# A change to a kernel

A Trainium2 kernel in raw Bass. Each change is traced through the code before it is run; then its result is given, and at the end why.

## The inputs

From the reference program:

~~~python
kernel_name = 'mk_adaln_ffn_d1_seqx_r4_e3c43f'
~~~

The reference program's inputs, by name, type and shape:

~~~text
x: float32 [16, 256, 512]
cond_2048: float32 [16, 512]
L0_cond_W_emb: float32 [512, 1024]
L0_cond_b_emb: float32 [1024]
L0_cond_g_norm: float32 [512]
L0_cond_W_qkv: float32 [512, 1536]
L0_cond_g_q: float32 [32]
L0_cond_g_k: float32 [32]
L0_cond_W_out: float32 [512, 512]
L0_ffn_w_fc: float32 [2048, 512]
L0_ffn_w_proj: float32 [512, 2048]
~~~

## The kernel

This version passes the check below. Parts that the changes do not touch are left out, as marked.

~~~python
from contextlib import ExitStack
import concourse.bass as bass
from concourse import mybir
F32 = mybir.dt.float32
F16 = mybir.dt.float16
BF16 = mybir.dt.bfloat16
ACT = mybir.ActivationFunctionType
ALU = mybir.AluOpType
AX = mybir.AxisListType.X
P = 128
B, N, D = 16, 256, 512
HEADS = 16
DH = D // HEADS
F = 4 * D
TT = N // P
KT = D // P
FT = F // P
HPG = P // DH
GROUPS = HEADS // HPG
QKV_W = 3 * D
EPS = 1e-6
LOGIT_SCALE = DH ** -0.5
UNITS = FT // 2
VW = DH + 1
MROW = 3 * DH
STACK_ROWS = MROW + 1
ROW_COPIES = 4
LO_Q, HI_Q, HI_K, LO_K = range(4)
V_SCALE = 16.0
WO_SCALE = 16.0
XN_SCALE = 16.0
XQ_SCALE = 16.0
WQ_SCALE = 64.0
QKV_SCALE = XQ_SCALE * WQ_SCALE
Y_SCALE = V_SCALE * WO_SCALE
HALVES = slice(0, D // 2), slice(D // 2, D)
PIECES = [(0, 0), (0, 1), (1, 0), (1, 1)]
MSX_UNIT, MAX_TURN_UNIT = 2, 5
MAX_BEFORE_LOW = [(8, 9, 10, 11), (), (12, 13), (14, 15), (), (), (), ()]
INPUT_LOW_UNIT = 1
BEHIND = 2
QKV = [[("qkv", n, k) for k in range(KT)] for n in range(4)]
V = [[("v", t, k) for k in range(KT)] for t in range(TT)]
PROJ0, PROJ1 = [[("proj", t, e) for e in range(UNITS)] for t in range(TT)]
FILLER = [QKV[1][0:2], QKV[1][2:4], PROJ1[0:2], PROJ1[2:4],
          PROJ1[4:5], QKV[2][0:2], QKV[2][2:4], PROJ1[5:6],
          QKV[3][0:2], QKV[3][2:4], PROJ1[6:7], PROJ1[7:8],
          V[0][0:2], PROJ0[0:2], V[0][2:3], V[0][3:4] + V[1][0:1]]
END = [HEADS - 2] + V[1][1:2] + [HEADS - 1] + V[1][2:4]
SQUARE_AT = {0: 0, 2: 1, 7: 2, 10: 3}
NORM_AT = {3: 0, 5: 1, 9: 2, 12: 3}
LAST_FILLER = {0: PROJ1[0:1], 1: PROJ1[1:2], 2: PROJ1[2:3], 3: PROJ1[3:4], 5: PROJ1[4:5], 6: PROJ1[5:6],
               7: PROJ1[6:7], 9: PROJ1[7:8], 10: PROJ0[0:1], 11: PROJ0[1:2], 12: PROJ0[2:3], 13: PROJ0[3:4],
               14: PROJ0[4:5]}
LAST_END = PROJ0[5:6]
LATE, TAIL_LATE = ((2, 4), (4, 5), (5, 8)), ((6, 7), (7, 8), (8, 8))
TAIL_FILLER = {0: PROJ1, 12: PROJ0[0:2]}
TAIL_SUMS = {5: (1,), 7: (2, 3, 4, 5, 6, 7)}
FIRST_FILLER = {1: QKV[1], 2: QKV[2], 3: QKV[3], 5: V[0], 7: V[1][0:2], 9: V[1][2:4]}
FIRST_V_AT = 9
SECOND_FILLER = {2: QKV[0][0:2], 3: QKV[0][2:4], 4: QKV[1][0:2], 5: QKV[1][2:4], 6: QKV[2][0:2], 7: QKV[2][2:4],
                 9: QKV[3][0:2], 10: QKV[3][2:4], 12: V[0][0:2], 14: V[0][2:3], 15: V[0][3:4] + V[1][0:1]}
SECOND_SQUARE_AT, SECOND_NORM_AT = {3: 0, 5: 1, 8: 2, 11: 3}, {4: 0, 7: 1, 10: 2, 13: 3}
SECOND_TURN_AT = {6: ("heads", 0), 7: ("piece", 0), 9: ("piece", 1), 10: ("heads", 1), 12: ("piece", 2),
                  14: ("heads", 2), 15: ("piece", 3)}
FIRST_SQUARE_AT, FIRST_NORM_AT = {0: 0, 1: 1, 3: 2, 5: 3}, {2: 0, 4: 1, 6: 2, 9: 3}
EARLY_RMS_AT = 3
FIRST_TURN_AT, FIRST_RMS_AT = {4: ("piece", 0), 6: ("piece", 1), 8: ("piece", 2), 10: ("piece", 3)}, 6
FIRST_MSX_AT, SECOND_MSX_AT = 5, 3
TURN_AT = {4: ("piece", 0), 6: ("heads", 0), 7: ("piece", 1), 8: ("rms", 0), 10: ("heads", 1),
           11: ("piece", 2), 12: ("stats", 0), 13: ("piece", 3), 15: ("heads", 2)}
FOLD_AT, SECOND_RMS_AT, RS2_AT, STAT_AT, OUT1_AT = 10, 3, 12, 14, 15
HSQ_UNIT = {2: 0, 4: 1, 6: 2}
HSQ_AT = {2: (3,), 4: (4,), 5: (5,), 8: (6,), 9: (7,)}
SUMS_BEFORE = {0: [("h", n) for n in range(1, UNITS)] + [("q", 1)], 7: [("q", n) for n in range(2, 6)],
               10: [("q", n) for n in range(6, 8)]}
SUMS_AFTER_LOW = 3
SCALE_AT, SECOND_SCALE_AT = {1: (0,), 2: (1,), 3: (2,), 4: (3,)}, {12: (0, 1), 13: (2, 3)}
MAGIC = 1.5 * 2.0 ** 23
WO_LOW_AT, G_K_AT = 2, 3
FC_ABS_AT = {1: 0, 3: 1, 5: 2, 7: 3}
PROJ_ABS_AT, PROJ_ABS_ORDER = {12: 0, 14: 1}, (0, 1, 3, 2)
DVE_ROUND_AT = {1: (0, 1), 4: (1, 0), 6: (1, 1), 9: (1, 2), 10: (1, 3)}
DVE_ROUNDS = [DVE_ROUND_AT[h] for h in sorted(DVE_ROUND_AT)]
POOL_ROUNDS = (2, 3, 0)
FC_CUT_AT = {3: 0, 5: 1}
SIGN_AT = {6: (1, 0), 8: (1, 1), 10: (1, 2), 12: (1, 3)}
SIGNS = [(0, 2), (0, 3)] + [SIGN_AT[h] for h in sorted(SIGN_AT)]
WQ_LOW_UNIT, WQ_LOW_AT = {0: (0, 0, KT), 2: (1, 0, KT // 2)}, {1: (1, KT // 2, KT), 2: (2, 0, KT)}
WQ_LOW_DONE = (1, 3, 4)
COLSUM_AT = {8: 0, 10: 1, 12: 2, 14: 3}
def place(h):
    return h % HPG * GROUPS + h // HPG
def nth(b, per, k):
    return b * per + k
def tile_no(t):
    return TT - t
def live(b):
    return b is not None and not (isinstance(b, int) and b < 0)
def stages(i):
    if not isinstance(i, int):
        return i - 2, i - 1, i, i + 1, i + 2
    return tuple(b if 0 <= b < B else None for b in range(i - 2, i + 3))
def first(b):
    return isinstance(b, int) and b == 0
def filler(i, h):
    if isinstance(i, int) and i == 0:
        return SECOND_FILLER.get(h, [])
    if isinstance(i, int) and i < 0:
        return FIRST_FILLER.get(h, [])
    if isinstance(i, int) and i == B - 1:
        return LAST_FILLER.get(h, [])
    if isinstance(i, int) and i == B:
        return TAIL_FILLER.get(h, [])
    return FILLER[h]
def last(b):
    return isinstance(b, int) and b == B - 1
def early(b):
    return isinstance(b, int) and b < 1
def held(b):
    return isinstance(b, int) and b == 1
def square_at(b):
    return FIRST_SQUARE_AT if first(b) else SECOND_SQUARE_AT if held(b) else SQUARE_AT
def turn_at(i):
    if isinstance(i, int) and i == -1:
        return FIRST_TURN_AT
    return SECOND_TURN_AT if isinstance(i, int) and i == 0 else TURN_AT
def rms_at(i):
    return FIRST_RMS_AT if i == -1 else SECOND_RMS_AT if i == 0 else None
def scale_at(i):
    return SECOND_SCALE_AT if i == 0 else SCALE_AT
def norm_at(b):
    return FIRST_NORM_AT if first(b) else SECOND_NORM_AT if held(b) else NORM_AT
def turn_uses(i):
    _, ffn, att, qkv, pre = stages(i)
    runs = {"y": ffn, "stats": ffn, "max": att, "heads": att, "piece": qkv, "rms": pre}
    if pre is not None and not early(pre):
        runs["rms"] = None
    uses = [("y", 0), ("y", 1), ("max", 0)] + [turn_at(i)[slot] for slot in sorted(turn_at(i))] + [("heads", 3)]
    return [use for use in uses if runs[use[0]] is not None]
FULL = len(turn_uses(1))
def turn_base(i):
    if isinstance(i, int):
        return sum(len(turn_uses(j)) for j in range(-2, i))
    return (i - 1) * FULL + turn_base(1)
def turn(i, use):
    return turn_base(i) + turn_uses(i if isinstance(i, int) else 1).index(use)
def adaln_ffn_kernel(nc, x, xT, condT, w_emb, b_emb, g_norm, g_qk, w_qkv, w_out, w_fcT, w_projT, out):
    with ExitStack() as ctx:
        def sb(name, shape, dt=F32):
            return ctx.enter_context(nc.sbuf_tensor(name, shape, dt))
        def bank(name):
            return ctx.enter_context(nc.psum_tensor(name, [P, 512], F32))
        def sem(name):
            return ctx.enter_context(nc.semaphore(name))
        wq_hi = sb("wq_hi", [P, KT, QKV_W], F16)
        wq_lo = sb("wq_lo", [P, KT, QKV_W], F16)
        wo_hi = sb("wo_hi", [P, KT, D], F16)
        wo_lo = sb("wo_lo", [P, KT, D], F16)
        fc_t = sb("fc_t", [P, KT, F], F16)
        proj_t = sb("proj_t", [P, FT, D], F16)
        ident = sb("ident", [P, P])
        ones = sb("ones", [P, P])
        ones16 = sb("ones16", [P, P], F16)
        half = sb("half", [P, HEADS])
        cond_sb = sb("cond_sb", [P, KT, B])
        bemb_sb = sb("bemb_sb", [P, 2 * KT])
        gn_sb = sb("gn_sb", [P, KT])
        gqk_sb = sb("gqk_sb", [P, 2])
        g_k = sb("g_k", [P, 1])
        mod_a = sb("mod_a", [P, KT, B])
        mod_s = sb("mod_s", [P, KT, B])
        cur_a = sb("cur_a", [P, KT])
        cur_s = sb("cur_s", [P, KT])
        parts = sb("parts", [P, 2, 4])
        total = sb("total", [P, 4])
        gam = sb("gam", [P, 2])
        den = sb("den", [P, 2])
        inv = sb("inv", [P, 2])
        magic = sb("magic", [P, 1])
        unmagic = sb("unmagic", [P, 1])
        g_fc16 = sb("g_fc16", [P, 1])
        g_inv = sb("g_inv", [P, 1])
        g_both = sb("g_both", [P, 1])
        colsum = sb("colsum", [P, D])
        xT_sb = sb("xT_sb", [P, KT, N])
        xtok = sb("xtok", [P, TT, D])
        xres = sb("xres", [P, TT, D])
        junk = sb("junk", [P, D], BF16)
        ssx = sb("ssx", [P, TT])
        msx = sb("msx", [P, TT])
        rx = sb("rx", [P, TT])
        rx_row = nc.dram_tensor("rx_row", (P, TT), F32).ap()
        rx_all = sb("rx_all", [P, N])
        xn_hi = sb("xn_hi", [P, KT, N], F16)
        xn_lo = sb("xn_lo", [P, KT, N], F16)
        sq = sb("sq", [P, 2, HEADS, DH + 1])
        ssq = sb("ssq", [P, 2, HEADS])
        rqk = sb("rqk", [P, 2, HEADS])
        qkn = sb("qkn", [P, 2, D])
        qkT = sb("qkT", [P, GROUPS, 4, N], F16)
        stk = sb("stk", [P, HEADS, 2, N], F16)
        v_hi = sb("v_hi", [P, TT, HEADS, VW], F16)
        v_lo = sb("v_lo", [P, TT, HEADS, DH], F16)
        rowmax = sb("rowmax", [P, TT, HEADS])
        mrow = sb("mrow", [P, N], F16)
        p_hi = sb("p_hi", [P, BEHIND + 1, TT, N], F16)
        p_lo = sb("p_lo", [P, BEHIND + 1, TT, N], F16)
        rden = sb("rden", [P, TT, HPG])
        o_sb = sb("o_sb", [P, 2, TT, P])
        oT_hi = sb("oT_hi", [P, GROUPS, N], F16)
        oT_lo = sb("oT_lo", [P, GROUPS, N], F16)
        bn = sb("bn", [P, TT, 6])
        mv = sb("mv", [P, TT, 2])
        var1 = sb("var1", [P, TT])
        rs1 = sb("rs1", [P, TT])
        nb1 = sb("nb1", [P, TT])
        xn1 = sb("xn1", [P, TT, D])
        yT_hi = sb("yT_hi", [P, KT, N], F16)
        yT_lo = sb("yT_lo", [P, KT, N], F16)
        hg = sb("hg", [P, UNITS, 512])
        hq = sb("hq", [P, UNITS, 512])
        hs = sb("hs", [P, 2, UNITS, 512], F16)
        acc = sb("acc", [P, 2, 512])
        accf = sb("accf", [P, 2, N])
        st = sb("st", [P, 2, TT])
        st_sum = sb("st_sum", [P, 2 * TT])
        st2 = sb("st2", [P, TT])
        var2 = sb("var2", [P, TT])
        rs2 = sb("rs2", [P, TT])
        c1 = sb("c1", [P, TT])
        c2 = sb("c2", [P, TT])
        c12 = sb("c12", [P, 1])
        neg_c2 = sb("neg_c2", [P, 1])
        res = sb("res", [P, D])
        u = xT_sb
        emb_raw = stk[:, :, :, :].rearrange("p h a n -> p (h a n)").bitcast(F32)
        fc_raw = fc_t[:, :, :].rearrange("p k n -> p (k n)").bitcast(F32)
        hs_raw = hs[:, :, :, :].rearrange("p a u n -> p (a u n)").bitcast(F32)
        proj_raw = proj_t[:, :, :].rearrange("p k n -> p (k n)").bitcast(F32)
        hg_raw = hg[:, :, :].rearrange("p u n -> p (u n)")
        hq_raw = hq[:, :, :].rearrange("p u n -> p (u n)")
        wq_raw = [fc_raw[:, 0:F], fc_raw[:, F:2 * F], hs_raw[:, 0:F]]
        wo_raw = fc_raw[:, 0:F]
        ffn_raw = [[proj_raw[:, 0:F], proj_raw[:, F:2 * F], hs_raw[:, F:2 * F], hg_raw[:, 0:F]],
                   [hq_raw[:, 0:F], hq_raw[:, F:2 * F], hs_raw[:, 0:F], hg_raw[:, F:2 * F]]]
        QB = [bank("QA"), bank("QB")]
        T = bank("T")
        FB = [bank("F0"), bank("F1")]
        SB = [bank("SA"), bank("SB")]
        PV = bank("PV")
        MB = [[FB[1], PV, QB[0], QB[1]]] * 2 + [[SB[0], PV, QB[0], QB[1]]] * 2
        MB_FIRST = [[FB[1], PV, QB[0], QB[1]], [FB[0], T, SB[0], SB[1]]] * 2
        ld_cond = sem("ld_cond")
        ld_const = sem("ld_const")
        ld_gqk = sem("ld_gqk")
        ld_emb = [sem(f"ld_emb{k}") for k in range(KT)]
        ld_wq = [sem(f"ld_wq{w}") for w in range(3)]
        ld_wo = sem("ld_wo")
        ld_fc = [sem(f"ld_fc{k}") for k in range(4)]
        ld_proj = [sem(f"ld_proj{k}") for k in range(4)]
        ld_xT = sem("ld_xT")
        ld_xtok = sem("ld_xtok")
        ld_xres = sem("ld_xres")
        ld_row = sem("ld_row")
        ld_all = sem("ld_all")
        ld_last = sem("ld_last")
        dma_m = sem("dma_m")
        dma_stk = [sem(f"dma_stk{j}") for j in range(HPG)]
        st_out = sem("st_out")
        c_id = sem("c_id")
        c_row = sem("c_row")
        c_ones16 = sem("c_ones16")
        c_pool = sem("c_pool")
        emb_done = sem("emb_done")
        emb_copied = sem("emb_copied")
        emb_turned = sem("emb_turned")
        s_bemb = sem("s_bemb")
        s_mod = sem("s_mod")
        s_gk = sem("s_gk")
        ld_ones = sem("ld_ones")
        wq_h = sem("wq_h")
        wq_l = sem("wq_l")
        fc_round = sem("fc_round")
        wo_i = sem("wo_i")
        wo_h = sem("wo_h")
        s_abs = sem("s_abs")
        s_tot = sem("s_tot")
        s_gam = sem("s_gam")
        s_thr = sem("s_thr")
        s_dround = sem("s_dround")
# ... lines 292 to 351 left out
        def run(iteration, qkv_weights, first_weights, last_weights):
            iteration(-2)
            qkv_weights()
            iteration(-1)
            first_weights()
            iteration(0)
            last_weights()
            for i in range(1, B + 2):
                iteration(i)
        def wait_scaled(engine, b):
            if early(b):
                engine.wait_ge(unturned, turn(b - 2, ("rms", 0)) + 1)
            else:
                engine.wait_ge(u_r, nth(b, KT, KT) - 1)
        def piece_bank(b, n):
            if held(b) and n == 2:
                return FB[1]
            return SB[n - 2] if first(b) and n >= 2 else QB[n % 2]
        def maxima_bank(b, g, j):
            return (MB_FIRST if first(b) else MB)[g][j]
        def score_banks(b):
            return SB + QB if last(b) else SB
        def score_bank(b, h):
            if first(b) and h in (2, 3):
                return FB[h - 2]
            banks = score_banks(b)
            return banks[h % len(banks)]
        def score_before(b, h):
            return h - 4 if first(b) and h < 6 else h - len(score_banks(b))
        def proj_bank(b, t, cols):
            return QB[0] if last(b) and t == 0 and cols == HALVES[1] else FB[t]
        def y_bank(b, t):
            return (PV if last(b) else FB[1]) if t else T
        def residue(b):
            return xtok if last(b) else xres
        def ternary_rows(w, k):
            return fc_t[:, k, :] if w == 0 else proj_t[:, 4 * k:4 * k + 4, :].rearrange("p k n -> p (k n)")
        def nothing():
            pass
        C_POOL = 7
# ... lines 392 to 401 left out
            def fc_weights(ks):
                for k in ks:
                    sp.dma_start(ffn_raw[0][k], w_fcT[k * P:(k + 1) * P, :]).then_inc(ld_fc[k], 16)
            def proj_weights(ks):
                for k in ks:
                    if k == 2:
                        sp.wait_ge(wq_l, WQ_LOW_DONE[2])
                    sp.dma_start(ffn_raw[1][k].rearrange("p (k n) -> p k n", k=KT),
                                 w_projT[k * KT * P:(k + 1) * KT * P, :].rearrange("(k p) n -> p k n", p=P)
                                 ).then_inc(ld_proj[k], 16)
            def input_tokens(b):
                if live(b - 1):
                    sp.wait_ge(ssx_r, nth(b - 1, TT, TT))
                sp.dma_start(xtok[:, :, :], x_t[b]).then_inc(ld_xtok, 16)
            def store_rms(b):
                sp.wait_ge(rx_r, nth(b, 1, 1))
                sp.dma_start(rx_row, rx[:, :]).then_inc(ld_row, 16)
            def spread_rms(b):
                sp.wait_ge(ld_row, nth(b, 16, 0))
                sp.dma_start(rx_all[:, :], rx_row.rearrange("p t -> (p t)").partition_broadcast(P)).then_inc(ld_all, 16)
            def maxima_row(i, att):
                sp.wait_ge(unturned, turn(i, ("max", 0)) + 1)
                sp.dma_start(stk[MROW:MROW + 1, :, 0, :], mrow[0:HEADS, :]).then_inc(dma_m, 16)
# ... lines 425 to 533 left out
                def rms(b):
                    pool.wait_ge(msx_r, nth(b, 1, 1))
                    pool.tensor_tensor(rx[:, :], msx[:, :], half[:, 0:TT], ALU.pow).then_inc(rx_r, 1)
                def add_h(n):
                    pool.wait_ge(gelu_r, nth(ffn, UNITS, n + 1))
                    if n > 1:
                        pool.wait_ge(sumh_r, nth(ffn, UNITS - 1, n - 1))
                    pool.tensor_tensor(acc[:, 0, :], hg[:, 0, :] if n == 1 else acc[:, 0, :], hg[:, n, :], ALU.add
                                       ).then_inc(sumh_r, 1)
                def add_q(n):
                    pool.wait_ge(hsq_r, nth(ffn, UNITS, n + 1))
                    if n > 1:
                        pool.wait_ge(sumq_r, nth(ffn, UNITS - 1, n - 1))
                    pool.tensor_tensor(acc[:, 1, :], hq[:, 0, :] if n == 1 else acc[:, 1, :], hq[:, n, :], ALU.add
                                       ).then_inc(sumq_r, 1)
# ... lines 549 to 577 left out
        def _(pe):
            def keep_busy(bank, count):
                for _ in range(count):
                    pe.matmul(bank[:, :], ones16[:, :], ones16[:, 0:1].to_broadcast([P, 512]), start=True, stop=True)
# ... lines 582 to 599 left out
            def weight_sums(w):
                pe.wait_ge(s_abs, 4 * (w + 1))
                pe.matmul(FB[w][:, 0:4], ones[:, :], parts[:, w, :], start=True, stop=True).then_inc(s_tot, 1)
            def column_sums(c):
                pe.wait_ge(s_sign, SIGNS.index((1, c)) + 1)
                for k in range(4 * c, 4 * c + 4):
                    mm = pe.matmul(FB[0][:, :], ones16[:, :], proj_t[:, k, :], start=(k == 0), stop=(k == FT - 1))
                if c == 3:
                    mm.then_inc(s_cs, 1)
            def split_mm(dst, x_hi, x_lo, w_hi, w_lo, first, last):
                pe.matmul(dst, x_hi, w_hi, start=first, stop=False)
                pe.matmul(dst, x_hi, w_lo, start=False, stop=False)
                return pe.matmul(dst, x_lo, w_hi, start=False, stop=last)
            def qkv_mm(dst, t, n, k):
                return split_mm(dst, xn_hi[:, k, t * P:(t + 1) * P], xn_lo[:, k, t * P:(t + 1) * P],
                                wq_hi[:, k, n * D:(n + 1) * D], wq_lo[:, k, n * D:(n + 1) * D],
                                k == 0, k == KT - 1)
# ... lines 617 to 620 left out
                def low_input():
                    for k in range(KT):
                        pe.wait_ge(xlo_r, k + 1)
                        mm = pe.matmul(dst, xn_lo[:, k, rows], wq_hi[:, k, cols], start=False,
                                       stop=(n == 0 and k == KT - 1))
                    return mm
                def low_weight():
                    pe.wait_ge(wq_l, WQ_LOW_DONE[w] - w)
                    for k in range(KT):
                        if k == KT // 2:
                            pe.wait_ge(wq_l, WQ_LOW_DONE[w])
                        mm = pe.matmul(dst, xn_hi[:, k, rows], wq_lo[:, k, cols], start=False,
                                       stop=(n == 1 and k == KT - 1))
                    return mm
# ... lines 635 to 649 left out
            def iteration(i):
                late, ffn, att, qkv, pre = stages(i)
                def open_turn(use):
                    before = turn(i, use)
                    if not (isinstance(before, int) and before == 0):
                        pe.wait_ge(unturned, before)
                def value_proj(t, k):
                    if k == 0 and first(qkv):
                        pe.wait_ge(wq_l, WQ_LOW_DONE[2])
                    if k == 0:
                        pe.wait_ge(qkn_r, nth(qkv, 4, (1 if first(qkv) else 3) + t))
                    mm = qkv_mm(QB[t][:, :], t, 2, k)
                    if k == KT - 1:
                        mm.then_inc(vproj_done, 1)
# ... lines 664 to 676 left out
                def y_turn(t):
                    pe.wait_ge(xn1_r, nth(ffn, TT, t + 1))
                    if t == 0:
                        open_turn(("y", 0))
                    elif att is not None:
                        pe.wait_ge(max_r, nth(att, HEADS, HPG + 1))
                    else:
                        pe.wait_ge(o_r, nth(ffn, GROUPS, GROUPS))
                    for k in range(KT):
                        mm = pe.transpose(y_bank(ffn, t)[:, k * P:(k + 1) * P], xn1[:, t, k * P:(k + 1) * P], ident[:, :])
                    mm.then_inc(turned, 1)
# ... lines 688 to 747 left out
                def heads_turn(g):
                    pe.wait_ge(o_r, nth(att, GROUPS, g + 1))
                    open_turn(("heads", g))
                    for t in range(TT):
                        mm = pe.transpose(T[:, t * P:(t + 1) * P], o_sb[:, g % 2, t, :], ident[:, :])
                    mm.then_inc(turned, 1)
# ... lines 754 to 803 left out
                def late_units(part):
                    if last(late):
                        if part == 0:
                            for cols in HALVES:
                                for e in range(2, UNITS):
                                    second(late, 0, e, cols)
                    elif late is not None:
                        for e in range(*(TAIL_LATE if last(ffn) else LATE)[part]):
                            second(late, 0, e)
                def up(n, cols):
                    for m in range(2):
                        dst = FB[(n + 1) % 2][:, m * N + cols.start:m * N + cols.stop]
                        for k in range(KT):
                            w = fc_t[:, k, (2 * n + m) * P:(2 * n + m + 1) * P]
                            pe.matmul(dst, w, yT_hi[:, k, cols], start=(k == 0), stop=False)
                            mm = pe.matmul(dst, w, yT_lo[:, k, cols], start=False, stop=(k == KT - 1))
                    return mm
# ... lines 821 to 866 left out
                for h in range(HEADS):
# ... lines 868 to 888 left out
                    if isinstance(i, int) and i == -1 and h == FIRST_V_AT:
                        weight_sums(0)
                    if isinstance(i, int) and i == 0 and h in COLSUM_AT:
                        column_sums(COLSUM_AT[h])
                    kind, n = turn_at(i).get(h, (None, 0))
                    if kind == "piece" and qkv is not None:
# ... lines 895 to 929 left out
        def _(act):
            def qkv_weights(ws):
                for w in ws:
                    act.wait_ge(ld_wq[w], 16)
                    act.activation(wq_hi[:, :, w * D:(w + 1) * D], wq_raw[w].rearrange("p (k n) -> p k n", k=KT),
                                   ACT.Identity, scale=WQ_SCALE).then_inc(wq_h, 1)
            def magnitudes(w, k):
                done = 4 * w + (PROJ_ABS_ORDER.index(k) if w else k)
                act.wait_ge((ld_fc, ld_proj)[w][k], 16)
                if done:
                    act.wait_ge(s_abs, done)
                act.activation(acc[:, :, :].rearrange("p s n -> p (s n)").bitcast(BF16), ffn_raw[w][k], ACT.Abs,
                               accum_out=parts[:, w, k:k + 1]).then_inc(s_abs, 1)
            def signs(w, k):
                if (w, k) in DVE_ROUNDS:
                    act.wait_ge(s_dround, DVE_ROUNDS.index((w, k)) + 1)
                else:
                    act.wait_ge(fc_round, POOL_ROUNDS.index(k) + 1)
                if w:
                    act.wait_ge(s_fcut, k // 2 + 1)
                act.activation(ternary_rows(w, k), ffn_raw[w][k], ACT.Sign, bias=unmagic[:, 0:1]).then_inc(s_sign, 1)
            def input_hi(b):
                act.wait_ge(cur_s_r, nth(b, 1, 1))
                if live(b - 1):
                    act.wait_ge(vproj_done, nth(b - 1, TT, TT))
                wait_scaled(act, b)
                for k in range(KT):
                    act.activation(xn_hi[:, k, :], u[:, k, :], ACT.Identity, bias=cur_s[:, k:k + 1]
                                   ).then_inc(xhi_r, 1)
            def input_squares(b):
                act.wait_ge(ld_xtok, nth(b, 16, 16))
                if live(b - 1):
                    act.wait_ge(msx_r, nth(b - 1, 1, 1))
                for t in range(TT):
                    if t or live(b - 1):
                        act.wait_ge(ssx_r, nth(b, TT, t) if t else nth(b - 1, TT, TT))
                    act.activation(junk[:, :], xtok[:, t, :], ACT.Square, accum_out=ssx[:, t:t + 1]
                                   ).then_inc(ssx_r, 1)
            def iteration(i):
# ... lines 969 to 973 left out
                def normed(t):
                    act.wait_ge(nb1_r, nth(ffn, TT, t + 1))
                    act.activation(xn1[:, t, :], SB[t][:, :], ACT.Identity, bias=nb1[:, t:t + 1],
                                   scale=rs1[:, t:t + 1]).then_inc(xn1_r, 1)
                def y_hi(t):
                    act.wait_ge(turned, turn(i, ("y", t)) + 1)
                    if live(ffn - 1) and t == 0:
                        act.wait_ge(fc_done, nth(ffn - 1, UNITS, UNITS))
                    act.activation(yT_hi[:, :, t * P:(t + 1) * P], y_bank(ffn, t)[:, :].rearrange("p (k n) -> p k n", k=KT),
                                   ACT.Copy).then_inc(yhi_r, 1)
# ... lines 984 to 1023 left out
                for h in range(HEADS):
# ... lines 1025 to 1071 left out
                    if kind == "heads" and att is not None:
                        heads_hi(i, att, n)
                    if isinstance(i, int) and i == 0 and h in SIGN_AT:
                        signs(*SIGN_AT[h])
                if qkv is not None and not first(qkv):
                    value_hi(qkv, 0)
# ... lines 1078 to 1081 left out
            def square_hidden(b, n):
                if live(b - 1) and n == 0:
                    act.wait_ge(sumq_r, nth(b - 1, UNITS - 1, UNITS - 1))
                act.activation(hq[:, n, :], hg[:, n, :], ACT.Square).then_inc(hsq_r, 1)
            def value_hi(b, t):
                act.wait_ge(vproj_done, nth(b, TT, t + 1))
                if live(b - 1):
                    act.wait_ge(pv_done, nth(b - 1, HEADS, HEADS))
                act.activation(v_hi[:, t, :, 0:DH], QB[t][:, :].rearrange("p (h d) -> p h d", h=HEADS),
                               ACT.Copy, scale=V_SCALE / QKV_SCALE).then_inc(vhi_r, 1)
            def heads_hi(i, att, g):
                act.wait_ge(turned, turn(i, ("heads", g)) + 1)
                if live(att - 1) and g == 0:
                    act.wait_ge(y_done, nth(att - 1, TT, TT))
                act.activation(oT_hi[:, g, :], T[:, 0:N], ACT.Copy).then_inc(ohi_r, 1)
# ... lines 1097 to 1099 left out
        def _(dve):
# ... lines 1101 to 1103 left out
            def mean_square(b):
                dve.wait_ge(ssx_r, nth(b, TT, TT))
                dve.tensor_scalar(msx[:, :], ssx[:, :], 1.0 / D, EPS, ALU.mult, ALU.add).then_inc(msx_r, 1)
# ... lines 1107 to 1118 left out
            def wq_low(w, k0, k1):
                dve.wait_ge(wq_h, w + 1)
                rows, cols = slice(k0, k1), slice(w * D, (w + 1) * D)
                dve.scalar_tensor_tensor(wq_lo[:, rows, cols],
                                         wq_raw[w].rearrange("p (k n) -> p k n", k=KT)[:, rows, :], WQ_SCALE,
                                         wq_hi[:, rows, cols], ALU.mult, ALU.subtract).then_inc(wq_l, 1)
            def dve_round(w, k):
                dve.wait_ge(s_thr, 2 * (w + 1))
                dve.wait_ge(s_abs, 4 * w + 4)
                dve.tensor_scalar(ffn_raw[w][k], ffn_raw[w][k], inv[:, w:w + 1], MAGIC, ALU.mult, ALU.add
                                  ).then_inc(s_dround, 1)
            def fc_cut(k):
                dst = ternary_rows(0, k)
                if k == 0:
                    dve.wait_ge(wo_h, 2)
                if k == 0:
                    dve.wait_ge(fc_round, POOL_ROUNDS.index(0) + 1)
                else:
                    dve.wait_ge(s_dround, DVE_ROUNDS.index((0, 1)) + 1)
                dve.tensor_scalar(dst, ffn_raw[0][k], MAGIC, 1.0, ALU.subtract, ALU.min).then_inc(s_cut, 1)
                dve.wait_ge(s_cut, k + 1)
                dve.tensor_scalar(dst, dst, -1.0, None, ALU.max).then_inc(s_fcut, 1)
            def inverse(w):
                dve.tensor_scalar(den[:, w:w + 1], gam[:, w:w + 1], EPS, None, ALU.add).then_inc(s_thr, 1)
                dve.wait_ge(s_thr, 2 * w + 1)
                dve.reciprocal(inv[:, w:w + 1], den[:, w:w + 1]).then_inc(s_thr, 1)
            def out_weights_lo():
                dve.wait_ge(wo_h, 1)
                dve.scalar_tensor_tensor(wo_lo[:, :, :].rearrange("p k n -> p (k n)"), wo_raw, WO_SCALE,
                                         wo_hi[:, :, :].rearrange("p k n -> p (k n)"), ALU.mult, ALU.subtract
                                         ).then_inc(wo_h, 1)
            def proj_magnitude():
                dve.wait_ge(s_tot, 2)
                dve.tensor_reduce(gam[:, 1:2], FB[1][:, 0:4], AX, ALU.add).then_inc(s_gam, 1)
                dve.wait_ge(s_gam, 2)
                dve.tensor_scalar(gam[:, 1:2], gam[:, 1:2], 1.0 / (D * F), None, ALU.mult).then_inc(s_gam, 1)
                dve.wait_ge(s_gam, 3)
                inverse(1)
                dve.tensor_scalar(g_fc16[:, :], gam[:, 0:1], 1.0 / XN_SCALE, None, ALU.mult).then_inc(s_gam, 1)
                dve.reciprocal(g_inv[:, :], gam[:, 0:1]).then_inc(s_gam, 1)
                dve.scalar_tensor_tensor(g_both[:, :], gam[:, 0:1], -1.0, gam[:, 1:2], ALU.mult, ALU.mult
                                         ).then_inc(s_gam, 1)
            def last_weights():
                dve.wait_ge(s_gam, 6)
            def input_lo(b, k):
                if k == 0:
                    dve.wait_ge(cur_s_r, nth(b, 1, 1))
                dve.wait_ge(xhi_r, nth(b, KT, k + 1))
                dve.scalar_tensor_tensor(xn_lo[:, k, :], u[:, k, :], cur_s[:, k:k + 1], xn_hi[:, k, :],
                                         ALU.add, ALU.subtract).then_inc(xlo_r, 1)
            def value_lo(b, t):
                dve.wait_ge(vhi_r, nth(b, TT, t + 1))
                dve.scalar_tensor_tensor(v_lo[:, t, :, :], QB[t][:, :].rearrange("p (h d) -> p h d", h=HEADS),
                                         V_SCALE / QKV_SCALE, v_hi[:, t, :, 0:DH], ALU.mult, ALU.subtract).then_inc(vlo_r, 1)
            def row_max(att, k):
                g, j = k // HPG, k % HPG
                if j == 0:
                    dve.wait_ge(max_done, nth(att, GROUPS, g + 1))
                col = j * GROUPS + g
                dve.tensor_reduce(rowmax[:, :, col:col + 1].rearrange("p t o -> p (t o)"),
                                  maxima_bank(att, g, j)[:, :].rearrange("p (t n) -> p t n", t=TT), AX, ALU.max
                                  ).then_inc(max_r, 1)
            def norm_stats(b, t):
                dve.wait_ge(y_done, nth(b, TT, t + 1))
                dve.bn_stats(bn[:, t, :], SB[t][:, :]).then_inc(bn_r, 1)
                dve.wait_ge(c_pool, C_POOL)
                dve.wait_ge(bn_r, nth(b, TT, t + 1))
                dve.bn_aggr(mv[:, t, :], bn[:, t, :]).then_inc(mv_r, 1)
                dve.wait_ge(mv_r, nth(b, TT, t + 1))
                dve.tensor_scalar(var1[:, t:t + 1], mv[:, t, 1:2], 1.0 / XN_SCALE ** 2,
                                  EPS * (Y_SCALE / XN_SCALE) ** 2, ALU.mult, ALU.add).then_inc(var1_r, 1)
            def norm_bias(b, t):
                dve.wait_ge(rs1_r, nth(b, TT, t + 1))
                dve.scalar_tensor_tensor(nb1[:, t:t + 1], mv[:, t, 0:1], -1.0, rs1[:, t:t + 1],
                                         ALU.mult, ALU.mult).then_inc(nb1_r, 1)
            def y_lo(i, b, t):
                half_y = slice(t * P, (t + 1) * P)
                dve.wait_ge(yhi_r, nth(b, TT, t + 1))
                dve.tensor_tensor(yT_lo[:, :, half_y], y_bank(b, t)[:, :].rearrange("p (k n) -> p k n", k=KT),
                                  yT_hi[:, :, half_y], ALU.subtract).then_inc(unturned, 1)
            def heads_out(att, g):
                dve.wait_ge(pv_done, nth(att, HEADS, HPG * (g + 1)))
                pv = PV[:, 0:TT * HPG * VW].rearrange("p (t j w) -> p t j w", t=TT, j=HPG)
                if g or live(att - 1):
                    dve.wait_ge(o_r, nth(att, GROUPS, g) if g else nth(att - 1, GROUPS, GROUPS))
                dve.reciprocal(rden[:, :, :], pv[:, :, :, DH]).then_inc(rden_r, 1)
                dve.wait_ge(rden_r, nth(att, GROUPS, g + 1))
                dve.tensor_tensor(o_sb[:, g % 2, :, :].rearrange("p t (j d) -> p t j d", j=HPG), pv[:, :, :, 0:DH],
                                  rden[:, :, :].unsqueeze(3).to_broadcast([P, TT, HPG, DH]), ALU.mult
                                  ).then_inc(o_r, 1)
            def heads_lo(att, g):
                dve.wait_ge(ohi_r, nth(att, GROUPS, g + 1))
                dve.tensor_tensor(oT_lo[:, g, :], T[:, 0:N], oT_hi[:, g, :], ALU.subtract).then_inc(unturned, 1)
            def result(b, t):
                dve.wait_ge(proj_done, nth(b, TT, tile_no(t)))
                if t:
                    dve.wait_ge(c_r, nth(b, 2, 2))
                if t == 0 or live(b - 1):
                    dve.wait_ge(out_r, nth(b, TT, 1) if t == 0 else nth(b - 1, TT, TT))
                dve.scalar_tensor_tensor(res[:, :], colsum[:, :], c1[:, t:t + 1], FB[t][:, :],
                                         ALU.mult, ALU.subtract).then_inc(res_r, 1)
            def residual(b, t):
                dve.wait_ge(res_r, nth(b, TT, tile_no(t)))
                if t and last(b):
                    dve.wait_ge(ld_last, 16)
                elif t:
                    dve.wait_ge(ld_xres, nth(b, 16, 16))
                dve.scalar_tensor_tensor(residue(b)[:, t, :], res[:, :], c2[:, t:t + 1], residue(b)[:, t, :],
                                         ALU.mult, ALU.add).then_inc(out_r, 1)
            def last_result(b):
                dve.wait_ge(c_r, nth(b, 2, 2))
                dve.tensor_tensor(c12[:, :], c1[:, 0:1], c2[:, 0:1], ALU.mult).then_inc(c12_r, 1)
                dve.tensor_scalar(neg_c2[:, :], c2[:, 0:1], -1.0, None, ALU.mult).then_inc(c12_r, 1)
                dve.wait_ge(c12_r, 2)
                dve.scalar_tensor_tensor(residue(b)[:, 0, :], colsum[:, :], c12[:, 0:1], residue(b)[:, 0, :],
                                         ALU.mult, ALU.add).then_inc(c12_r, 1)
                dve.wait_ge(c12_r, 3)
                for n, cols in enumerate(HALVES):
                    dve.wait_ge(proj_done, nth(b, TT, 2 + n))
                    dve.scalar_tensor_tensor(residue(b)[:, 0, cols], proj_bank(b, 0, cols)[:, cols], neg_c2[:, 0:1],
                                             residue(b)[:, 0, cols], ALU.mult, ALU.add).then_inc(out_r, 1)
            def add_squares(b, n):
                dve.wait_ge(hsq_r, nth(b, UNITS, n + 1))
                if n > 1:
                    dve.wait_ge(sumq_r, nth(b, UNITS - 1, n - 1))
                else:
                    dve.wait_ge(fold_r, nth(b - 1, 1, 1))
                dve.tensor_tensor(acc[:, 1, :], hq[:, 0, :] if n == 1 else acc[:, 1, :], hq[:, n, :], ALU.add
                                  ).then_inc(sumq_r, 1)
            def input_shift(b):
                if live(b - 1):
                    dve.wait_ge(xlo_r, nth(b - 1, KT, KT))
                dve.tensor_scalar(cur_s[:, :], mod_s[:, :, bass.ds(b, 1)].rearrange("p k o -> p (k o)"),
                                  XQ_SCALE, None, ALU.mult).then_inc(cur_s_r, 1)
            def input_gain(b):
                if live(b - 1):
                    wait_scaled(dve, b - 1)
                dve.tensor_scalar(cur_a[:, :], mod_a[:, :, bass.ds(b, 1)].rearrange("p k o -> p (k o)"),
                                  XQ_SCALE, None, ALU.mult).then_inc(cur_a_r, 1)
            def scale_input(b, k):
                rx_by_t = rx_all[:, :].rearrange("q (p t) -> q t p", t=TT)
                if k == 0:
                    dve.wait_ge(ld_all, nth(b, 16, 0))
                    dve.wait_ge(cur_a_r, nth(b, 1, 1))
                    dve.wait_ge(ld_xT, nth(b, 16, 16))
                by_t = xT_sb[:, k, :].rearrange("q (t p) -> q t p", t=TT)
                dve.scalar_tensor_tensor(by_t, by_t, cur_a[:, k:k + 1], rx_by_t, ALU.mult, ALU.mult).then_inc(u_r, 1)
            def iteration(i):
# ... lines 1267 to 1271 left out
                def maxes(ks):
                    if att is not None:
                        for k in ks:
                            row_max(att, k)
# ... lines 1276 to 1332 left out
                for h in range(HEADS):
# ... lines 1334 to 1348 left out
                    if isinstance(i, int) and i == -1 and h in WQ_LOW_AT:
                        wq_low(*WQ_LOW_AT[h])
                    if isinstance(i, int) and i == -1 and h == G_K_AT:
                        dve.wait_ge(ld_gqk, 16)
                        dve.tensor_tensor(g_k[:, :], gqk_sb[:, 0:1], gqk_sb[:, 1:2], ALU.mult).then_inc(s_gk, 1)
# ... lines 1354 to 1416 left out
                    if h == STAT_AT and ffn is not None:
                        dve.wait_ge(rs2_r, nth(ffn, 1, 1))
                        dve.tensor_scalar(c1[:, :], st[:, 0, :], g_inv[:, 0:1], None, ALU.mult).then_inc(c_r, 1)
                        dve.tensor_scalar(c2[:, :], rs2[:, :], g_both[:, 0:1], None, ALU.mult).then_inc(c_r, 1)
                    if isinstance(i, int) and i == 0 and h == WO_LOW_AT:
                        out_weights_lo()
                    if isinstance(i, int) and i == 0 and h in FC_CUT_AT:
                        fc_cut(FC_CUT_AT[h])
                    if isinstance(i, int) and i == 0 and h in DVE_ROUND_AT:
                        dve_round(*DVE_ROUND_AT[h])
                    if isinstance(i, int) and i == 0 and h == HEADS - 1:
                        dve.wait_ge(s_cs, 1)
# ... lines 1429 to 1442 left out
def kernel(x, cond_2048, L0_cond_W_emb, L0_cond_b_emb, L0_cond_g_norm, L0_cond_W_qkv, L0_cond_g_q, L0_cond_g_k,
# ... lines 1444 to 1448 left out
    def columns(v):
        return np.asarray(v).reshape(-1, P).T
    inputs = {
# ... lines 1452 to 1457 left out
        "g_qk": np.stack([np.tile(np.asarray(g), HPG) for g in (L0_cond_g_q, L0_cond_g_k)], axis=1),
# ... lines 1459 to 1465 left out
    args = [nc.dram_tensor(k, a.shape, mybir.dt.from_np(a.dtype), kind="ExternalInput").ap()
            for k, a in arrays.items()]
    out = nc.dram_tensor("out", (B, N, D), F32, kind="ExternalOutput").ap()
# ... lines 1469 to 1472 left out
~~~

## The check

Each version is built for the chip and then run in the instruction-level simulator with its race detector on. The run must end, and the outputs must be finite and agree with the reference within bounds. A version can fail by a data race, a semaphore race, a deadlock, NaN or inf, wrong values, a read of memory that it has not written, or a refusal by the build. The simulator fills memory that was never written with NaN and refuses most reads of bytes that still belong to an earlier tile.

## Change 1, to the kernel above

~~~diff
--- before.py
+++ after.py
@@ -60,7 +60,7 @@
 FIRST_V_AT = 9
 SECOND_FILLER = {2: QKV[0][0:2], 3: QKV[0][2:4], 4: QKV[1][0:2], 5: QKV[1][2:4], 6: QKV[2][0:2], 7: QKV[2][2:4],
                  9: QKV[3][0:2], 10: QKV[3][2:4], 12: V[0][0:2], 14: V[0][2:3], 15: V[0][3:4] + V[1][0:1]}
-SECOND_SQUARE_AT, SECOND_NORM_AT = {3: 0, 5: 1, 8: 2, 11: 3}, {4: 0, 7: 1, 10: 2, 13: 3}
+SECOND_SQUARE_AT, SECOND_NORM_AT = {3: 0, 5: 1, 8: 2, 11: 3}, {5: 0, 7: 1, 10: 2, 13: 3}
 SECOND_TURN_AT = {6: ("heads", 0), 7: ("piece", 0), 9: ("piece", 1), 10: ("heads", 1), 12: ("piece", 2),
                   14: ("heads", 2), 15: ("piece", 3)}
 FIRST_SQUARE_AT, FIRST_NORM_AT = {0: 0, 1: 1, 3: 2, 5: 3}, {2: 0, 4: 1, 6: 2, 9: 3}
@@ -75,20 +75,20 @@
 SUMS_BEFORE = {0: [("h", n) for n in range(1, UNITS)] + [("q", 1)], 7: [("q", n) for n in range(2, 6)],
                10: [("q", n) for n in range(6, 8)]}
 SUMS_AFTER_LOW = 3
-SCALE_AT, SECOND_SCALE_AT = {1: (0,), 2: (1,), 3: (2,), 4: (3,)}, {12: (0, 1), 13: (2, 3)}
+SCALE_AT, SECOND_SCALE_AT = {1: (0,), 2: (1,), 3: (2,), 4: (3,)}, {11: (0, 1), 14: (2, 3)}
 MAGIC = 1.5 * 2.0 ** 23
-WO_LOW_AT, G_K_AT = 2, 3
+WO_LOW_AT, G_K_AT = 12, 3
 FC_ABS_AT = {1: 0, 3: 1, 5: 2, 7: 3}
 PROJ_ABS_AT, PROJ_ABS_ORDER = {12: 0, 14: 1}, (0, 1, 3, 2)
-DVE_ROUND_AT = {1: (0, 1), 4: (1, 0), 6: (1, 1), 9: (1, 2), 10: (1, 3)}
+DVE_ROUND_AT = {1: (0, 1), 6: (1, 0), 8: (1, 1), 9: (1, 2), 10: (1, 3)}
 DVE_ROUNDS = [DVE_ROUND_AT[h] for h in sorted(DVE_ROUND_AT)]
 POOL_ROUNDS = (2, 3, 0)
-FC_CUT_AT = {3: 0, 5: 1}
-SIGN_AT = {6: (1, 0), 8: (1, 1), 10: (1, 2), 12: (1, 3)}
+FC_CUT_AT = {2: 0, 4: 1}
+SIGN_AT = {7: (1, 0), 9: (1, 1), 11: (1, 2), 12: (1, 3)}
 SIGNS = [(0, 2), (0, 3)] + [SIGN_AT[h] for h in sorted(SIGN_AT)]
 WQ_LOW_UNIT, WQ_LOW_AT = {0: (0, 0, KT), 2: (1, 0, KT // 2)}, {1: (1, KT // 2, KT), 2: (2, 0, KT)}
 WQ_LOW_DONE = (1, 3, 4)
-COLSUM_AT = {8: 0, 10: 1, 12: 2, 14: 3}
+COLSUM_AT = {9: 0, 11: 1, 13: 2, 14: 3}
 def place(h):
     return h % HPG * GROUPS + h // HPG
 def nth(b, per, k):
~~~

### Trace

1. The diff, in order.
- `SECOND_NORM_AT`: the norm of piece 0 for batch 1 moves from h=4 to h=5 (`qkn`, `rqk`, its semaphores).
- `SECOND_SCALE_AT`: chunks (0, 1) move from h=12 to 11, and (2, 3) from 13 to 14 (`xT_sb`, `u_r`).
- `WO_LOW_AT`: 2 to 12. `out_weights_lo()` moves (`wo_lo`, `wo_raw`, `wo_h`).
- `DVE_ROUND_AT`: (1, 0) moves from 4 to 6, and (1, 1) from 6 to 8 (`ffn_raw[1]`, `s_dround`).
- `FC_CUT_AT`: 3 to 2 and 5 to 4 (`fc_t[:, 0:2, :]`, `s_cut`, `s_fcut`, a wait on `wo_h`).
- `SIGN_AT`: 6, 8, 10 become 7, 9, 11, with 12 kept (`proj_t`, `s_sign`).
- `COLSUM_AT`: 8, 10, 12 become 9, 11, 13, with 14 kept (bank `FB[0]`, `s_cs`).

2. Norm of piece 0. `norm_at(1)` returns `SECOND_NORM_AT`, and `SECOND_SQUARE_AT` stays {3: 0, 5: 1, 8: 2, 11: 3}. Squares 0 and 1 are now both due by h=5, before or together with norm 0. `qkn`, `sq` and `rqk` have two slots each, and pieces 0 and 1 plausibly take different ones. The first turn of piece 0 stays at h=7 in `SECOND_TURN_AT`, so norm 0 keeps two slots of lead. The waits in the norm itself are in left-out lines of `iteration`, so nothing more is claimed here.

3. Scaling. For i=0, `pre` is 2. `scale_input(2, 0)` waits `ld_all`, `cur_a_r` and `ld_xT` before its first write. Chunks still go in the order 0, 1, 2, 3, so `u_r` counts the same way. Is the row needed by h=11 available? `spread_rms` and `store_rms` run on SP after `rx_r`, from Pool's `rms`, which needs `msx_r`. `SECOND_MSX_AT` is 3, well ahead of 11. The exact slot of `input_gain` is left out; no cycle is visible in the printed lines.

4. Rounds. Sorting `DVE_ROUND_AT` by h gives 1, 6, 8, 9, 10, hence `DVE_ROUNDS` = (0,1), (1,0), (1,1), (1,2), (1,3), the same list as before. `signs(1, 0)` waits for `s_dround` 2, `signs(1, 1)` for 3, `signs(1, 2)` for 4 and `signs(1, 3)` for 5. The increments come in that order on the Vector queue, so the indices hold.

5. Signs against the raw weights. `ternary_rows(1, 0)` is `proj_t[:, 0:4, :]`: 4 × 512 × 2 = 4096 bytes per partition. `ffn_raw[0][0]` is `proj_raw[:, 0:F]`, or 2048 × 4 = 8192 bytes, which covers `proj_t` chunks 0 to 7. `signs(1, 0)` and `signs(1, 1)` therefore must follow `fc_cut(0)`, and `act.wait_ge(s_fcut, k // 2 + 1)` asks 1 for k=0, 1 and 2 for k=2, 3. That wait is right, provided that `s_fcut` is ever raised.

6. Column sums. `SIGNS` = (0,2), (0,3), (1,0), (1,1), (1,2), (1,3). `column_sums(0)` waits `s_sign` 3, and c=3 waits 6. The accumulation in `FB[0]` starts at h=9 rather than 8 and still ends at h=14; only its first matmul sets `start`. Beginning later narrows its hold on the bank. Its gate again goes back to `s_fcut` through the signs.

7. The cuts and the low output weights. Which bytes do they share? `wo_raw = fc_raw[:, 0:F]` is 8192 bytes of `fc_t`, chunks 0 and 1 of 4096 bytes each. `fc_cut(0)` writes `fc_t[:, 0, :]`, so the wait in it protects the raw output weights:
`if k == 0: dve.wait_ge(wo_h, 2)`.
The reader is `out_weights_lo`:
`dve.wait_ge(wo_h, 1)`, then the `scalar_tensor_tensor` into `wo_lo` with `.then_inc(wo_h, 1)`.
The first increment belongs to the `wo_hi` conversion, whose code is left out. The second is the one in `out_weights_lo`.

8. Vector queue in iteration 0, before the change:
- h=1: `dve_round(0, 1)`, `s_dround` becomes 1.
- h=2: `out_weights_lo()` passes at `wo_h` 1 and raises it to 2.
- h=3: `fc_cut(0)` passes at `wo_h` 2.
- h=5: `fc_cut(1)`.

9. The same queue after the change:
- h=1: `dve_round(0, 1)`.
- h=2: `h == WO_LOW_AT` is false, since 12 is asked. `h in FC_CUT_AT` is true, so `fc_cut(0)` issues `dve.wait_ge(wo_h, 2)`.
- h=4: `fc_cut(1)`, behind that wait.
- h=12: `out_weights_lo()`, also behind it.
The wait at h=2 needs an increment that stands ten slots later on the same engine. The Trainium skill's overview says that each engine has one instruction stream and program counter, and its PSUM page calls the VectorE queue strict FIFO, so nothing behind the wait can overtake it.

10. Could another engine bring `wo_h` to 2? The printed code raises `wo_h` only in `out_weights_lo`. The value 1 that it waits for means that the `wo_hi` result is complete, and the value 2 in `fc_cut(0)` means that both readers of `wo_raw` are done. If the hidden conversion raised it twice, waiting for 1 before reading the whole of `wo_hi` would cover only half of it, and 2 would not cover the low part. The printed uses fit one hidden increment. With `wo_h` at 1 the Vector engine stops for ever.

11. What follows. `s_fcut` stays 0, so the Scalar engine stops at h=7 in `signs(1, 0)`, if not sooner for lack of Vector results. The PE cannot pass `column_sums(0)` at h=9. No operand or shape changed, so the build has no new rule to refuse. The premature overwrite of `wo_raw` never executes, because the wait holds it back; the fault is thus not a race or wrong weights.

12. Weighing. The scale, round, sign and column-sum shifts keep their counts and show no fault in printed lines. The norm shift rests partly on left-out lines. The exchange of `fc_cut(0)` and `out_weights_lo()` is met at h=2 of iteration 0 on every schedule, ahead of the other moved slots. The forecast is a deadlock: the Vector engine waiting for `wo_h` 2, which only its own later instruction supplies.

Verdict before the run: it deadlocks (chance of passing: 2 in 100).

### Result

The version deadlocked.

~~~text
DeadlockException: Deadlock detected!
simulate(): machine quiescent with 49 timeline(s) still parked — deadlock:
  core 0 I-110: parked on SemWait { wait: SyncWait { sync_type: semaphore, id: 205, ant_name: Some("rx_r"), wait_mode: sem_ge_imm, wait_value: Some(3), wait_reg: None }, receive_overhead_ns: 0 }
  core 0 I-12938: parked on SemWait { wait: SyncWait { sync_type: semaphore, id: 160, ant_name: Some("s_done"), wait_mode: sem_ge_imm, wait_value: Some(7), wait_reg: None }, receive_overhead_ns: 8 }
  core 0 I-15974: parked on SemWait { wait: SyncWait { sync_type: semaphore, id: 146, ant_name: Some("wo_h"), wait_mode: sem_ge_imm, wait_value: Some(2), wait_reg: None }, receive_overhead_ns: 11 }
  core 0 I-1847: parked on SemWait { wait: SyncWait { sync_type: semaphore, id: 190, ant_name: Some("plo_r"), wait_mode: sem_ge_imm, wait_value: Some(4), wait_reg: None }, receive_overhead_ns: 29 }
[cut]
~~~

## Trying a fix

Steps 7 to 10 found it: I-15974, parked on `wo_h` for 2, is the wait in `fc_cut(0)`. `WO_LOW_AT` = 12 set it off and must return to 2; `out_weights_lo()` stands before `fc_cut` within a slot, so `FC_CUT_AT` keeps its move.

~~~diff
--- before.py
+++ after.py
@@ -78,5 +78,5 @@
 SCALE_AT, SECOND_SCALE_AT = {1: (0,), 2: (1,), 3: (2,), 4: (3,)}, {11: (0, 1), 14: (2, 3)}
 MAGIC = 1.5 * 2.0 ** 23
-WO_LOW_AT, G_K_AT = 12, 3
+WO_LOW_AT, G_K_AT = 2, 3
 FC_ABS_AT = {1: 0, 3: 1, 5: 2, 7: 3}
 PROJ_ABS_AT, PROJ_ABS_ORDER = {12: 0, 14: 1}, (0, 1, 3, 2)
~~~

At h=2 of iteration 0 `out_weights_lo()` now raises `wo_h` before `fc_cut(0)` waits for 2, and `wo_raw` is read before it is overwritten. The cut at h=2 also asks `fc_round` 3 one slot earlier; the Pool code behind that count is left out, so a second cycle is possible but unlikely. The moved rounds, signs and column sums keep their orders and counts. The norm and scale moves rest partly on left-out waits, which leaves some risk. Chance of passing: 86 in 100.

The patched version passed the check.

The patched version passed, so the order of `out_weights_lo()` and `fc_cut(0)` is restored; it was not run on a chip. The patch cures the fault and gives up the late slot of the low output weights. "must return to 2" is too strong: a later slot for `FC_CUT_AT` 0 would allow a later `WO_LOW_AT` as far as this order goes, for example 3 for both. Keeping 12 would put the cut behind `signs(1, 0)` at h=7, which waits for `s_fcut`, so the signs might have to move too. The message names no engine, so that I-15974 is the wait in `fc_cut(0)` was inferred from the code; a wait for `wo_h` 2 in left-out lines would print the same. Calling a second cycle unlikely rested on left-out Pool code. The other moves were only run together.

## Why change 1 failed

The rule that decides the case is that a wait cannot be met by an instruction behind it in the same stream. It comes from the code's semaphore counts together with the Trainium skill's overview and its PSUM page: one instruction stream per engine, and a strict FIFO for VectorE. Before the change the slots 2 and 3 kept `out_weights_lo()` ahead of `fc_cut(0)`. A chip would hang too, by that rule; not run there.

The trace in hindsight. The forecast of a deadlock was right. Step 9 decided it and holds. Step 10 rested on the left-out `wo_hi` conversion: it inferred one hidden increment from how the counts are used. The message confirms that `wo_h` did not reach 2 and so settles that doubt. Steps 2 and 3 left the norm's own waits and the slot of `input_gain` open; the patched version keeps the changed norm and scale slots and passes, so they do not break the check. No second fault showed.

To carry over. When a slot table moves work within one engine's stream, list each semaphore that the moved block waits on or raises, and check that the instruction raising it to the awaited value does not now stand later in the same stream than the wait.
